# A change to a kernel

A Trainium2 kernel in Tile for eight cores. Each change is traced through the code before it is run; then its result is given, and at the end why.

## The inputs

From the reference program:

~~~python
kernel_name = 'mk_seq_preln_d1_jaxref_r8_a874c9'
~~~

The reference program's inputs, by name, type and shape, before any split over the cores:

~~~text
L0_attn_x: bfloat16 [4, 1024, 128]
L0_attn_Wq: bfloat16 [128, 128]
L0_attn_bq: bfloat16 [128]
L0_attn_Wk: bfloat16 [128, 128]
L0_attn_bk: bfloat16 [128]
L0_attn_Wv: bfloat16 [128, 128]
L0_attn_bv: bfloat16 [128]
L0_attn_Wo: bfloat16 [128, 128]
L0_attn_bo: bfloat16 [128]
L0_ffn_Wqkv: bfloat16 [6, 128, 3072]
L0_ffn_q_scale: bfloat16 [6, 64]
L0_ffn_k_scale: bfloat16 [6, 64]
L0_ffn_Wo: bfloat16 [6, 1024, 128]
L0_ffn_ln_g: bfloat16 [6, 128]
L0_ffn_ln_b: bfloat16 [6, 128]
L0_ffn_W1: bfloat16 [6, 128, 682]
L0_ffn_b1: bfloat16 [6, 682]
L0_ffn_W2: bfloat16 [6, 341, 128]
L0_ffn_b2: bfloat16 [6, 128]
~~~

## The kernel

This version passes the check below.

~~~python
import math
import ml_dtypes
import numpy as np
import concourse.bass as bass
from concourse import mybir
AF = mybir.ActivationFunctionType
ALU = mybir.AluOpType
BF = mybir.dt.bfloat16
F32 = mybir.dt.float32
DEPTH = 6
T = 512
HALO = 33
NEG = -1.0e30
def input_shard_spec():
    return {"L0_attn_x": (("core_a", "core_b"), None, None)}
def _consts():
    p = np.arange(128)
    ident = np.eye(128)
    cen = np.eye(128) - 1.0 / 128
    ones = np.full((128, 128), 1.0 / 128)
    bd32 = (p[:, None] // 32 == p[None, :] // 32).astype(np.float64)
    bd8 = (p[:, None] // 8 == p[None, :] // 8).astype(np.float64)
    rk = p % 32
    c = np.arange(64)
    pat = np.where(c[None, :] < 32, rk[:, None] >= c[None, :], rk[:, None] <= c[None, :] - 32)
    pat = np.where(pat, 0.0, NEG)
    half = np.arange(0, 64, 2, dtype=np.float32)
    inv_freq = 1.0 / 10000.0 ** (half / 64)
    base = (half + 0.4 * 64) / (1.4 * 64)
    t = np.arange(-32, 512, dtype=np.float64)
    ang = t[None, :] * inv_freq.astype(np.float64)[:, None]
    sc = base.astype(np.float64)[:, None] ** ((t[None, :] - 240) / 16.0)
    rep = lambda a: np.tile(a, (4, 1))
    sel = (p[:, None] // 32 == np.arange(32)[None, :] % 4).astype(np.float64)
    bsel = np.zeros((128, 4, 128))
    for sl in range(4):
        for hh in range(4):
            bsel[32 * sl + hh, sl, 32 * hh:32 * hh + 32] = 1.0
    bsel = bsel.reshape(128, 512)
    cq, sq = rep(np.cos(ang) * sc)[:, 32:], rep(np.sin(ang) * sc)[:, 32:]
    ck, sk = rep(np.cos(ang) / sc), rep(np.sin(ang) / sc)
    seg = lambda q, k: np.concatenate([q[:, :32], k[:, :64], q[:, 32:256], k[:, 64:288], q[:, 256:], k[:, 288:]], 1)
    ct, st = seg(cq, ck), seg(sq, sk)
    parts = dict(ident=ident, cen=cen, ones=ones, bd32=bd32, bd8=bd8, pat=pat, sel=sel, bsel=bsel, ct=ct, st=st)
    offs, cur = {}, 0
    for k, v in parts.items():
        offs[k] = (cur, v.shape[1])
        cur += v.shape[1]
    return np.concatenate(list(parts.values()), 1).astype(ml_dtypes.bfloat16), offs
def kernel(tc, ins, outs):
    nc = tc.nc
    PSUM = bass.MemoryType.PSUM
    carr, coff = _consts()
    cdram = nc.inline_tensor(np.ascontiguousarray(carr), name="kconsts")
    fm = np.zeros((2, 128, 33), np.float32)
    fm[0, :, 1:] = NEG
    fm[1, :, 0] = 1.0
    fdram = nc.inline_tensor(fm, name="kflags")
    half_s = nc.sync.snap(nc.sync.partition_id() % 2)
    half_v = nc.vector.snap(nc.vector.partition_id() % 2)
    slot_v = nc.vector.snap(nc.vector.partition_id() // 2 * 2)
    x = ins["L0_attn_x"]
    out = outs[0]
    from contextlib import ExitStack
    with ExitStack() as es:
        pool = lambda name, bufs, **kw: es.enter_context(tc.tile_pool(name=name, bufs=bufs, **kw))
        cp = pool("const", 1)
        wp = pool("weights", 1)
        sp = pool("work", 1)
        s2 = pool("work2", 2)
        ps = pool("psum", 1, space=PSUM)
        flg = cp.tile([128, 33], F32, name="flg")
        nc.sync.dma_start(out=flg[:], in_=fdram[bass.ds(half_s, 1), :, :].rearrange("o p c -> p (o c)"))
        cst = cp.tile([128, carr.shape[1]], BF, name="cst")
        nsm = coff["ct"][0]
        nc.scalar.dma_start(out=cst[:, :nsm], in_=cdram[:, :nsm])
        xtok = sp.tile([128, 8, 128], BF, name="xtok", tag="xtok")
        for i in range(2):
            nc.sync.dma_start(out=xtok[:, 4 * i:4 * i + 4], in_=x[0, 512 * i:512 * i + 512, :].rearrange("(b p) c -> p b c", p=128))
        watt = cp.tile([128, 4, 128], BF, name="watt")
        for i, n in enumerate("qkvo"):
            nc.gpsimd.dma_start(out=watt[:, i], in_=ins["L0_attn_W" + n][:, :])
        batt = cp.tile([1, 4, 128], BF, name="batt")
        for i, n in enumerate("qkvo"):
            nc.scalar.dma_start(out=batt[:, i], in_=ins["L0_attn_b" + n][:].unsqueeze(0))
        nc.scalar.dma_start(out=cst[:, nsm:], in_=cdram[:, nsm:])
        C = {k: cst[:, o:o + n] for k, (o, n) in coff.items()}
        rows = cp.tile([6, 64 * 2 + 128 * 3 + 682], BF, name="rows")
        ro, cur = {}, 0
        for k in ("q_scale", "k_scale", "ln_g", "ln_b", "b2", "b1"):
            n = ins["L0_ffn_" + k].shape[1]
            nc.gpsimd.dma_start(out=rows[:, cur:cur + n], in_=ins["L0_ffn_" + k][:, :])
            ro[k] = cur
            cur += n
        WQ, WO, W1, W2 = [], [], [], []
        def load_wq(l):
            wq = wp.tile([128, 3072], BF, name="wq", tag="wq", bufs=3)
            for tg in range(8):
                wsrc = ins["L0_ffn_Wqkv"][l][:, 256 * tg:256 * tg + 256].rearrange("p (h u i) -> p u h i", h=4, u=2)
                wdst = wq[:, 256 * tg:256 * tg + 256].rearrange("p (u h i) -> p u h i", h=4, u=2)
                for u in range(2):
                    nc.sync.dma_start(out=wdst[:, u], in_=wsrc[:, u])
            nc.sync.dma_start(out=wq[:, 2048:3072], in_=ins["L0_ffn_Wqkv"][l][:, 2048:3072])
            return wq
        for l in range(DEPTH):
            WQ.append(load_wq(l))
            wo = wp.tile([128, 8, 128], BF, name=f"wo{l}")
            w1 = wp.tile([128, 682], BF, name=f"w1_{l}")
            w2 = wp.tile([128, 3, 128], BF, name=f"w2_{l}")
            nc.sync.dma_start(out=wo[:], in_=ins["L0_ffn_Wo"][l].rearrange("(c p) o -> p c o", p=128))
            nc.sync.dma_start(out=w1[:], in_=ins["L0_ffn_W1"][l])
            nc.sync.dma_start(out=w2[:, 0:2], in_=ins["L0_ffn_W2"][l, 0:256].rearrange("(c p) o -> p c o", p=128))
            nc.sync.dma_start(out=w2[0:85, 2], in_=ins["L0_ffn_W2"][l, 256:341])
            WO.append(wo); W1.append(w1); W2.append(w2)
        bk = lambda name="pq", n=512, bufs=2: ps.tile([128, n], F32, name=name, tag=name, bufs=bufs)
        act = nc.scalar.activation
        epsb = cp.tile([128, 1], F32, name="epsb")
        nc.vector.memset(epsb[:], 1e-5)
        rbias = cp.tile([128, 1], F32, name="rbias")
        nc.vector.memset(rbias[:], 15.0 * math.log(2.0))
        onesr = cp.tile([1, 128], BF, name="onesr")
        nc.vector.memset(onesr[:], 1.0)
        vec = cp.tile([128, 64], F32, name="vec")
        vps = bk()
        vo = {}
        cur = 0
        I6 = C["ident"][0:6, 0:6]
        for k in ("q_scale", "k_scale"):
            for u in range(2):
                src = rows[:, ro[k] + 32 * u:ro[k] + 32 * u + 32].unsqueeze(1).to_broadcast([6, 4, 32])
                rep = s2.tile([6, 4, 32], BF, name="rep", tag="rep")
                nc.vector.tensor_copy(rep[:], src)
                nc.tensor.matmul(vps[:, cur:cur + 6], rep[:].rearrange("p h i -> p (h i)"), I6, start=True, stop=True)
                vo[k, u] = cur
                cur += 6
        for k in ("ln_g", "ln_b", "b2"):
            nc.tensor.matmul(vps[:, cur:cur + 6], rows[:, ro[k]:ro[k] + 128], I6, start=True, stop=True)
            vo[k] = cur
            cur += 6
        nc.vector.tensor_copy(vec[:, 0:cur], vps[:, 0:cur])
        b1c = cp.tile([128, 36], F32, name="b1c")
        CH = [(0, 128), (128, 128), (256, 85)]
        vps2 = bk()
        for g in range(2):
            for c, (o, n) in enumerate(CH):
                i = 6 * (3 * g + c)
                nc.tensor.matmul(vps2[0:n, i:i + 6], rows[:, ro["b1"] + 341 * g + o:ro["b1"] + 341 * g + o + n], I6, start=True, stop=True)
                nc.vector.tensor_copy(b1c[0:n, i:i + 6], vps2[0:n, i:i + 6])
        vps3 = bk()
        for i in range(4):
            nc.tensor.matmul(vps3[:, i:i + 1], batt[:, i], C["ident"][0:1, 0:1], start=True, stop=True)
        bvec = cp.tile([128, 4], F32, name="bvec")
        nc.vector.tensor_copy(bvec[:], vps3[:, 0:4])
        wT = cp.tile([128, 4, 128], BF, name="wT")
        for i in range(4):
            tp = ps.tile([128, 128], BF, name="tp", tag="lp", bufs=1)
            nc.tensor.transpose(tp[:], watt[:, i], C["ident"])
            nc.scalar.copy(wT[:, i], tp[:])
        ACT_SETS = {"cur": None, "prev": []}
        def dep(a, b):
            tc.add_manual_dep(a.ins, b.ins.name, mybir.DependencyInfo(mybir.DependencyClass.NoSync, mybir.DependencyReason.DATA), reason="act table order")
        def use_set(name):
            p = nc.scalar.preload_act_table_set(name)
            for i in ACT_SETS["prev"]:
                dep(p, i)
            ACT_SETS["cur"], ACT_SETS["prev"] = p, []
        def tact(*a, **k):
            i = nc.scalar.activation(*a, **k)
            dep(i, ACT_SETS["cur"])
            ACT_SETS["prev"].append(i)
            return i
        use_set("natural_log_exp_and_others")
        mhalf = cp.tile([128, 1], F32, name="mhalf")
        nc.vector.memset(mhalf[:], -0.5)
        def layernorm_stats(c_ps, n, name, dt=F32):
            sq = s2.tile([128, 512], BF, name="ln_sq", tag="ln_sq", bufs=1)
            act(sq[:, :n], c_ps, AF.Square)
            v_ps = ps.tile([128, 512], F32, name="ln_v", tag="lp", bufs=1)
            nc.tensor.matmul(v_ps[:, :n], C["ones"], sq[:, :n], start=True, stop=True)
            rs = s2.tile([128, 512], F32, name="ln_r", tag="ln_r", bufs=1)
            tact(rs[:, :n], v_ps[:, :n], AF.Ln, bias=epsb[:])
            if dt == BF:
                rb = s2.tile([128, 320], BF, name="ln_rb", tag="ln_rb")
                tact(rb[:, :n], rs[:, :n], AF.Exp, scale=-0.5)
                return rb
            tact(rs[:, :n], rs[:, :n], AF.Exp, scale=-0.5)
            return rs
        xT = sp.tile([128, 64 + 1024], BF, name="xT")
        xn = sp.tile([128, 64 + 1024], BF, name="xn")
        nc.vector.memset(xT[:, 0:64], 0.0)
        nc.vector.memset(xn[:, 0:64], 0.0)
        for i in range(2):
            tp = ps.tile([128, 512], BF, name="tp4", tag="s", bufs=1)
            for j in range(4):
                nc.tensor.transpose(tp[:, 128 * j:128 * j + 128], xtok[:, 4 * i + j], C["ident"])
            xs_ = xT[:, 64 + 512 * i:64 + 512 * i + 512]
            nc.vector.tensor_copy(xs_, tp[:])
            c_ps = bk()
            nc.tensor.matmul(c_ps[:], C["cen"], xs_, start=True, stop=True)
            rs = layernorm_stats(c_ps[:], 512, "x")
            nc.vector.tensor_tensor(xn[:, 64 + 512 * i:64 + 512 * i + 512], c_ps[:], rs[:], op=ALU.mult)
        NQ = 576
        xo = sp.tile([128, NQ], BF, name="xo")
        xq = sp.tile([128, NQ], BF, name="xq")
        off_v = half_v * 512
        nc.vector.tensor_copy(xq[:], xn[:, bass.ds(off_v, NQ)])
        nc.vector.tensor_copy(xo[:], xT[:, bass.ds(off_v, NQ)])
        ksb = sp.tile([128, 8, 128], BF, name="ksb", tag="ksb")
        vsb = sp.tile([128, 8, 130], BF, name="vsb")
        nc.vector.memset(vsb[:, :, 128:130], 1.0)
        for i in range(2):
            kp = bk()
            vp = bk()
            for j in range(4):
                blk = xn[:, 64 + 128 * (4 * i + j):64 + 128 * (4 * i + j) + 128]
                nc.tensor.matmul(kp[:, 128 * j:128 * j + 128], blk, wT[:, 1], start=True, stop=False)
                nc.tensor.matmul(kp[:, 128 * j:128 * j + 128], onesr[:], batt[:, 1], start=False, stop=True)
                nc.tensor.matmul(vp[:, 128 * j:128 * j + 128], blk, wT[:, 2], start=True, stop=False)
                nc.tensor.matmul(vp[:, 128 * j:128 * j + 128], onesr[:], batt[:, 2], start=False, stop=True)
            ke = s2.tile([128, 512], F32, name="ke", tag="ke", bufs=1)
            kr = s2.tile([128, 512], F32, name="kr", tag="kr", bufs=1)
            nc.vector.tensor_scalar(ke[:], kp[:], 0.0, None, op0=ALU.min)
            act(kr[:], kp[:], AF.Relu)
            tact(ke[:], ke[:], AF.Exp)
            nc.vector.tensor_tensor(ksb[:, 4 * i:4 * i + 4].rearrange("p b c -> p (b c)"), ke[:], kr[:], op=ALU.add)
            nc.vector.tensor_copy(vsb[:, 4 * i:4 * i + 4, 0:128], vp[:].rearrange("p (b c) -> p b c", b=4))
        kv = ps.tile([128, 130], F32, name="kv", tag="lp", bufs=1)
        for b in range(8):
            nc.tensor.matmul(kv[:], ksb[:, b], vsb[:, b], start=(b == 0), stop=(b == 7))
        kvm = sp.tile([128, 128], BF, name="kvm")
        ksm = sp.tile([128, 128], BF, name="ksm")
        ksum = sp.tile([128, 1], F32, name="ksum")
        nc.vector.tensor_tensor(kvm[:], kv[:, 0:128], C["bd8"], op=ALU.mult)
        nc.vector.tensor_copy(ksum[:], kv[:, 128:129])
        nc.vector.tensor_scalar(ksm[:], C["bd8"], ksum[:], None, op0=ALU.mult)
        x2 = sp.tile([128, NQ], F32, name="x2")
        XA0 = XA = sp.tile([128, 225], F32, name="XA0")
        XB0 = XB = sp.tile([128, 320], F32, name="XB0")
        for (o, n) in ((64, 512), (0, 64)):
            qp = bk()
            nc.tensor.matmul(qp[:, :n], wT[:, 0], xq[:, o:o + n], start=True, stop=True)
            qe = s2.tile([128, 512], F32, name="ke", tag="ke", bufs=1)
            qr = s2.tile([128, 512], F32, name="kr", tag="kr", bufs=1)
            nc.vector.tensor_scalar(qe[:, :n], qp[:, :n], bvec[:, 0:1], 0.0, op0=ALU.add, op1=ALU.min)
            act(qr[:, :n], qp[:, :n], AF.Relu, bias=bvec[:, 0:1])
            q1 = s2.tile([128, 512], BF, name="q1", tag="q1", bufs=1)
            tact(qe[:, :n], qe[:, :n], AF.Exp)
            nc.vector.tensor_tensor(q1[:, :n], qe[:, :n], qr[:, :n], op=ALU.add)
            num = bk()
            den = ps.tile([128, 512], F32, name="den", tag="lp", bufs=1)
            nc.tensor.matmul(num[:, :n], kvm[:], q1[:, :n], start=True, stop=True)
            nc.tensor.matmul(den[:, :n], ksm[:], q1[:, :n], start=True, stop=True)
            dcl = s2.tile([128, 512], F32, name="ke", tag="ke", bufs=1)
            nc.vector.tensor_scalar(dcl[:, :n], den[:, :n], 1e-6, None, op0=ALU.max)
            rc = s2.tile([128, 512], F32, name="kr", tag="kr", bufs=1)
            tact(rc[:, :n], dcl[:, :n], AF.Ln)
            tact(rc[:, :n], rc[:, :n], AF.Exp, scale=-1.0)
            at = s2.tile([128, 512], BF, name="q1", tag="q1", bufs=1)
            nc.vector.tensor_tensor(at[:, :n], num[:, :n], rc[:, :n], op=ALU.mult)
            op_ = bk()
            nc.tensor.matmul(op_[:, :n], wT[:, 3], at[:, :n], start=True, stop=True)
            nc.vector.scalar_tensor_tensor(x2[:, o:o + n], op_[:, :n], bvec[:, 3:4], xo[:, o:o + n], op0=ALU.add, op1=ALU.add)
            x2b = s2.tile([128, 512], BF, name="q1", tag="q1", bufs=1)
            nc.scalar.copy(x2b[:, :n], x2[:, o:o + n])
            m_ps = bk()
            nc.tensor.matmul(m_ps[:, :n], C["ones"], x2b[:, :n], start=True, stop=True)
            xc = s2.tile([128, 512], F32, name="xc", tag="xc", bufs=1)
            nc.vector.tensor_tensor(xc[:, :n], x2[:, o:o + n], m_ps[:, :n], op=ALU.subtract)
            rs = layernorm_stats(xc[:, :n], n, "x2")
            if n == 512:
                nc.vector.tensor_tensor(XA[:], xc[:, 31:256], rs[:, 31:256], op=ALU.mult)
                nc.vector.tensor_tensor(XB[:, 64:320], xc[:, 256:512], rs[:, 256:512], op=ALU.mult)
                nc.vector.tensor_tensor(XB[:, 33:64], xc[:, 0:31], rs[:, 0:31], op=ALU.mult)
            else:
                nc.vector.tensor_tensor(XB[:, 0:33], xc[:, 31:64], rs[:, 31:64], op=ALU.mult)
        flag = flg[:, 0:1]
        firstm = cp.tile([128, 32], BF, name="firstm")
        nc.vector.tensor_copy(firstm[:], flg[:, 1:33])
        fmask = cp.tile([128, 64], F32, name="fmask")
        nc.vector.memset(fmask[:], 1.0)
        nc.vector.tensor_scalar(fmask[0:64, 0:32], fmask[0:64, 0:32], flg[0:64, 0:1], None, op0=ALU.mult)
        nc.vector.tensor_scalar(fmask[64:128, 0:33], fmask[64:128, 0:33], flg[64:128, 0:1], None, op0=ALU.mult)
        def rnorm(dst, ss, P, shape):
            m = s2.tile([128] + shape, F32, name="rn", tag="rn")
            nc.vector.tensor_scalar(m[0:P], ss, 1e-24, 2.0**30, op0=ALU.max, op1=ALU.mult)
            tact(m[0:P], m[0:P], AF.Ln)
            tact(dst, m[0:P], AF.Exp, scale=-0.5, bias=rbias[0:P])
        def ffps(name, shape):
            return ps.tile([128] + shape, F32, name=name, tag="ff", bufs=1)
        def ffn_ln(l, n, xsm, name):
            c_ps = ffps("c_ps", [320])
            nc.tensor.matmul(c_ps[:, :n], C["cen"], xsm, start=True, stop=True)
            cb = s2.tile([128, 320], BF, name="cb", tag="cb", bufs=1)
            nc.vector.tensor_copy(cb[:, :n], c_ps[:, :n])
            sq = s2.tile([128, 320], BF, name="ln_sqb", tag="ln_sqb", bufs=1)
            act(sq[:, :n], cb[:, :n], AF.Square)
            v_ps = ffps("v_ps", [320])
            nc.tensor.matmul(v_ps[:, :n], C["ones"], sq[:, :n], start=True, stop=True)
            rs = s2.tile([128, 320], F32, name="ln_rf", tag="ln_rf", bufs=1)
            tact(rs[:, :n], v_ps[:, :n], AF.Ln, bias=epsb[:])
            rb = s2.tile([128, 320], BF, name="ln_rb", tag="ln_rb", bufs=1)
            tact(rb[:, :n], rs[:, :n], AF.Exp, scale=-0.5)
            t1 = s2.tile([128, 320], BF, name="t1", tag="t1", bufs=1)
            nc.vector.tensor_tensor(t1[:, :n], cb[:, :n], rb[:, :n], op=ALU.mult)
            t2 = s2.tile([128, 320], BF, name="t2", tag="t2", bufs=1)
            nc.vector.tensor_scalar(t2[:, :n], t1[:, :n], vec[:, vo["ln_g"] + l:vo["ln_g"] + l + 1],
                                    vec[:, vo["ln_b"] + l:vo["ln_b"] + l + 1], op0=ALU.mult, op1=ALU.add)
            return t2
        def ffn(l, groups, t2):
            hh = [s2.tile([128, 320], BF, name=f"h{c}", tag=f"h{c}", bufs=1) for c in range(3)]
            for (c0, c1) in groups:
                n = c1 - c0
                per = 3 if n <= 64 else 1
                for k0 in range(0, 3, per):
                    ag = ffps("ag", [per, 2, 64 if per == 3 else 256])
                    for c in range(k0, k0 + per):
                        o, kc = CH[c]
                        for w in range(2):
                            nc.tensor.matmul(ag[0:kc, c - k0, w, :n], W1[l][:, 341 * (1 - w) + o:341 * (1 - w) + o + kc], t2[:, c0:c1], start=True, stop=True)
                    for c in range(k0, k0 + per):
                        o, kc = CH[c]
                        ge = s2.tile([128, 256], BF, name="ge", tag="ge")
                        i = 6 * (3 + c) + l
                        tact(ge[0:kc, :n], ag[0:kc, c - k0, 0, :n], AF.Gelu, bias=b1c[0:kc, i:i + 1])
                        i = 6 * c + l
                        av = s2.tile([128, 256], BF, name="av", tag="av")
                        nc.vector.tensor_scalar(av[0:kc, :n], ag[0:kc, c - k0, 1, :n], b1c[0:kc, i:i + 1], None, op0=ALU.add)
                        nc.vector.tensor_tensor(hh[c][0:kc, c0:c1], av[0:kc, :n], ge[0:kc, :n], op=ALU.mult)
            f_ps = ffps("f_ps", [320])
            n = groups[-1][1]
            for c, (o, kc) in enumerate(CH):
                nc.tensor.matmul(f_ps[:, :n], W2[l][0:kc, c], hh[c][0:kc, :n], start=(c == 0), stop=(c == 2))
            return f_ps
        acc = cp.tile([128, 2, 9 * DEPTH], F32, name="acc")
        mode = {"exact": False, "n": 0}
        tiny = cp.tile([128, 1], F32, name="tiny")
        nc.vector.memset(tiny[:], 2.0**-62)
        eye = cp.tile([128, 32], BF, name="eye")
        nc.vector.tensor_tensor(eye[:], C["ident"][:, 0:32], C["ident"][:, 32:64], op=ALU.add)
        nc.vector.tensor_tensor(eye[:], eye[:], C["ident"][:, 64:96], op=ALU.add)
        nc.vector.tensor_tensor(eye[:], eye[:], C["ident"][:, 96:128], op=ALU.add)
        nbd = cp.tile([128, 128], BF, name="nbd")
        nc.vector.tensor_scalar(nbd[:], C["bd32"], -1.0, None, op0=ALU.mult)
        class St:
            pass
        def prep(l):
            S = St()
            S.l = l
            S.tc, S.ts = {}, {}
            for st, o, segs in ((0, 0, ((0, 32, "q_scale"), (32, 96, "k_scale"), (96, 320, "q_scale"), (320, 544, "k_scale"))),
                                (1, 544, ((0, 256, "q_scale"), (256, 512, "k_scale")))):
                S.tc[st] = s2.tile([128, 2, (544, 512)[st]], BF, name="tcs", tag=f"tcs{st}", bufs=1)
                S.ts[st] = s2.tile([128, 2, (544, 512)[st]], BF, name="tsn", tag=f"tsn{st}", bufs=1)
                for (c0, c1, nm) in segs:
                    sc = [vec[:, vo[nm, u] + l:vo[nm, u] + l + 1] for u in range(2)]
                    for u in range(2):
                        nc.vector.tensor_scalar(S.tc[st][:, u, c0:c1], C["ct"][:, o + c0:o + c1], sc[u], 1.0, op0=ALU.mult, op1=ALU.mult)
                        nc.vector.tensor_scalar(S.ts[st][:, u, c0:c1], C["st"][:, o + c0:o + c1], sc[1 - u], (-1.0, 1.0)[u], op0=ALU.mult, op1=ALU.mult)
            S.wv = WQ[l][:, 0:2048].rearrange("p (t g u i) -> p t g u i", t=2, g=4, u=2)
            S.wvv = WQ[l][:, 2048:3072].rearrange("p (g h d) -> p h g d", g=4, h=4)
            S.v = {0: s2.tile([128, 2, 256], BF, name="vH", tag="vH"), 1: s2.tile([128, 7, 256], BF, name="vA", tag="vA"),
                   8: s2.tile([128, 8, 256], BF, name="vB", tag="vB", bufs=1)}
            S.obA = s2.tile([128, 4, 2, 256], BF, name="obA", tag="obA", bufs=1)
            S.obB = s2.tile([128, 4, 2, 256], BF, name="obB", tag="obB", bufs=1)
            S.xm = s2.tile([128, T], F32, name="xm", tag="xm")
            S.q, S.k = {}, {}
            return S
        def shift_A(S, XA):
            S.XA = XA
            S.xsA = s2.tile([128, 224], BF, name="xsA", tag="xsA")
            nc.vector.tensor_copy(S.xsA[0:64, :], XA[0:64, 1:225])
            nc.vector.tensor_copy(S.xsA[64:128, :], XA[64:128, 0:224])
        def shift_BH(S, XB):
            S.XB = XB
            S.xsB = s2.tile([128, 256], BF, name="xsB", tag="xsB")
            S.xsH = s2.tile([128, 64], BF, name="xsH", tag="xsH")
            nc.vector.tensor_tensor(S.xsH[0:64, 0:63], XB[0:64, 1:64], fmask[0:64, 0:63], op=ALU.mult)
            nc.vector.tensor_tensor(S.xsH[64:128, :], XB[64:128, 0:64], fmask[64:128, :], op=ALU.mult)
            nc.vector.tensor_copy(S.xsH[0:64, 63:64], S.XA[0:64, 0:1])
            nc.vector.tensor_copy(S.xsB[0:64, :], XB[0:64, 64:320])
            nc.vector.tensor_copy(S.xsB[64:128, 0:1], S.XA[64:128, 224:225])
            nc.vector.tensor_copy(S.xsB[64:128, 1:256], XB[64:128, 64:319])
        def values(S, xs, col0, ws):
            vt = S.v[max(ws[0], 0)]
            for i0 in range(0, len(ws), 2):
                w2 = ws[i0:i0 + 2]
                vp = bk()
                for i in range(len(w2)):
                    c = col0 + 32 * (i0 + i)
                    for h in range(4):
                        nc.tensor.matmul(vp[32 * h:32 * h + 32, 256 * i:256 * i + 256], xs[:, c:c + 32], S.wvv[:, h], start=True, stop=True)
                nc.scalar.copy(vt[:, i0:i0 + len(w2)].rearrange("p w c -> p (w c)"), vp[:, 0:256 * len(w2)])
        def subtract_max(s_ps, nw):
            sT = s2.tile([128, 8, 2, 32], F32, name="sT", tag="xc", bufs=1)
            nc.vector.transpose(sT[:, :nw].rearrange("p w s q -> p (w s q)"), s_ps.rearrange("p w s q -> p (w s q)"))
            mx = s2.tile([128, 8], BF, name="mx", tag="mx", bufs=1)
            nc.vector.tensor_reduce(mx[:, :nw], sT[:, :nw].rearrange("p w s k -> p w (s k)"), axis=mybir.AxisListType.X, op=ALU.max)
            E = s2.tile([128, 8, 32], BF, name="E", tag="E", bufs=1)
            nc.vector.tensor_tensor(E[:, :nw], mx[:, :nw].unsqueeze(2).to_broadcast([128, nw, 32]),
                                    eye[:].unsqueeze(1).to_broadcast([128, nw, 32]), op=ALU.mult)
            for s in range(2):
                nc.tensor.matmul(s_ps[:, :, s], nbd[:], E[:, :nw], start=False, stop=True, skip_group_check=True)
        def softmax(s_ps, nw):
            if mode["exact"]:
                subtract_max(s_ps, nw)
                acc_col = lambda k: {}
            else:
                n = mode["n"]
                mode["n"] = n + 1
                acc_col = lambda k: {"accum_out": acc[:, k, n:n + 1]}
            p = s2.tile([128, 8, 2, 32], BF, name="p", tag="p")
            tact(p[:, :nw].rearrange("p w s q -> p (w s q)"), s_ps.rearrange("p w s q -> p (w s q)"), AF.Exp, scale=8.0, **acc_col(0))
            lp = ps.tile([128, 8, 32], F32, name="lp", tag="lp", bufs=1)
            for s in range(2):
                nc.tensor.matmul(lp[:, :nw], C["bd32"], p[:, :nw, s], start=(s == 0), stop=(s == 1))
            lln = s2.tile([128, 8, 32], F32, name="lln", tag="lln")
            tact(lln[:, :nw], lp[:, :nw], AF.Ln, bias=tiny[:])
            li = s2.tile([128, 8, 32], BF, name="li", tag="li")
            tact(li[:, :nw], lln[:, :nw], AF.Exp, scale=-1.0, **acc_col(1))
            pn = s2.tile([128, 8, 2, 32], BF, name="pn", tag="pn")
            nc.vector.tensor_tensor(pn[:, :nw], p[:, :nw], li[:, :nw].unsqueeze(2).to_broadcast([128, nw, 2, 32]), op=ALU.mult)
            return pn
        def project(S, st, pr):
            n = (224, 256)[st]
            xs = S.xsB if st else S.xsA
            rot, sqs = {}, {}
            for gi in range(2):
                g = 2 * pr + gi
                for t in range(2):
                    pp = ps.tile([128, 2, 256], F32, name="pq", tag="pq", bufs=2)
                    for u in range(2):
                        nc.tensor.matmul(pp[:, u, :n], S.wv[:, t, g, u], xs[:], start=True, stop=True)
                    raw = s2.tile([128, 2, 256], BF, name="raw", tag="raw")
                    nc.scalar.copy(raw[:, :, :n], pp[:, :, :n])
                    sq = s2.tile([128, 2, 256], BF, name="sqt", tag="sqt", bufs=4)
                    nc.vector.tensor_tensor(sq[:, :, :n], raw[:, :, :n], raw[:, :, :n], op=ALU.mult)
                    sqs[t, gi] = sq
                    c0 = (96 + 224 * t, 256 * t)[st]
                    A = s2.tile([128, 2, 256], BF, name="rA", tag="rA")
                    B = s2.tile([128, 2, 256], BF, name="rB", tag="rB")
                    nc.vector.tensor_tensor(A[:, :, :n], raw[:, :, :n], S.tc[st][:, :, c0:c0 + n], op=ALU.mult)
                    nc.vector.tensor_tensor(B[:, :, :n], raw[:, ::-1, :n], S.ts[st][:, :, c0:c0 + n], op=ALU.mult)
                    R = s2.tile([128, 2, 256], BF, name="rR", tag=f"rR{t}{gi}")
                    nc.gpsimd.tensor_tensor(R[:, :, :n], A[:, :, :n], B[:, :, :n], op=ALU.add)
                    rot[t, gi] = R
            ssc = ps.tile([128, 256], F32, name="ssc", tag="ss", bufs=1)
            for u in range(2):
                for t in range(2):
                    for gi in range(2):
                        sl = 2 * t + gi
                        nc.tensor.matmul(ssc[32 * sl:32 * sl + 32, :n], C["sel"], sqs[t, gi][:, u, :n], start=(u == 0), stop=(u == 1),
                                         tile_position=(0, 32 * sl))
            rc16 = s2.tile([128, 256], BF, name="rc16", tag="rc16")
            rnorm(rc16[:, :n], ssc[:, :n], 128, [n])
            for gi in range(2):
                g = 2 * pr + gi
                rbp = ps.tile([128, 2, 256], F32, name="rbp", tag="ss", bufs=1)
                for t in range(2):
                    sl = 2 * t + gi
                    nc.tensor.matmul(rbp[:, t, :n], C["bsel"][:, 128 * sl:128 * sl + 128], rc16[:, :n], start=True, stop=True)
                rb = s2.tile([128, 2, 256], BF, name="rb", tag="rb")
                nc.scalar.copy(rb[:, :, :n], rbp[:, :, :n])
                for t in range(2):
                    d = s2.tile([128, 2, 256], BF, name=f"qk{t}", tag=f"qk{t}{st}{g}", bufs=1 if t == 0 or st else 2)
                    nc.vector.tensor_tensor(d[:, :, :n], rot[t, gi][:, :, :n],
                                            rb[:, t, :n].unsqueeze(1).to_broadcast([128, 2, n]), op=ALU.mult)
                    (S.q, S.k)[t][st, g] = d
        def keys(S, g, w):
            if w < 1:
                return S.kH, g, 32 + 32 * (w + 1)
            if w < 8:
                return S.k[0, g], None, 32 * (w - 1)
            return S.k[1, g], None, 32 * (w - 8)
        def queries(S, g, w):
            if w < 1:
                return S.kH, g, 0
            if w < 8:
                return S.q[0, g], None, 32 * (w - 1)
            return S.q[1, g], None, 32 * (w - 8)
        def at(tb, P, u, n):
            t, g, c = tb
            return t[P, u, c:c + n] if g is None else t[P, g, u, c:c + n]
        def vals(S, w, P, g):
            b, o = (0, -1) if w < 1 else (1, 1) if w < 8 else (8, 8)
            return S.v[b][P, w - o, 64 * g:64 * g + 64]
        def sim(S, g, dst, kw, qw, n):
            for u in range(2):
                for h in range(4):
                    P = slice(32 * h, 32 * h + 32)
                    nc.tensor.matmul(dst(P), at(keys(S, g, kw), P, u, 32), at(queries(S, g, qw), P, u, n), start=False,
                                     stop=True, tile_position=(32 * h, 32 * h), skip_group_check=True)
        def attend(S, st, pr):
            w0, w1 = ((2, 8), (8, 16))[st]
            nw = w1 - w0
            off = (64, 0)[st]
            o_ps = ps.tile([128, 2, 2, 256], F32, name="o_ps", tag="o", bufs=1)
            firsts = {}
            for gi in range(2):
                g = 2 * pr + gi
                s_ps = ps.tile([128, 512], F32, name="s_ps", tag="s", bufs=1)
                nc.tensor.matmul(s_ps[:, 0:64 * nw], C["ident"], C["pat"].unsqueeze(1).to_broadcast([128, nw, 64]), start=True, stop=True)
                for kw in range(w0 - 1, w1):
                    c0, c1 = max(64 * (kw - w0) + 32, 0), min(64 * (kw - w0) + 96, 64 * nw)
                    sim(S, g, lambda P: s_ps[P, c0:c1], kw, max(kw, w0), c1 - c0)
                pn = softmax(s_ps[:, 0:64 * nw].rearrange("p (w s q) -> p w s q", s=2, q=32), nw)
                pnf = pn[:].rearrange("p w s q -> p (w s q)")
                for kw in range(w0 - 1, w1):
                    c0, c1 = max(64 * (kw - w0) + 32, 0), min(64 * (kw - w0) + 96, 64 * nw)
                    q0 = off + max(32 * (kw - w0), 0)
                    for h in range(4):
                        P = slice(32 * h, 32 * h + 32)
                        D = slice(64 * (h % 2), 64 * (h % 2) + 64)
                        st_ = kw == w0 - 1 and gi == 0
                        i = nc.tensor.matmul(o_ps[D, h // 2, gi, q0:q0 + (c1 - c0)], vals(S, kw, P, g),
                                             pnf[P, c0:c1], start=st_, stop=True,
                                             tile_position=(32 * h, 64 * (h % 2)), skip_group_check=True)
                        if st_:
                            firsts[h] = i
                        elif kw == w0 - 1:
                            dep(i, firsts[h])
            ob = (S.obA, S.obB)[st]
            nc.vector.tensor_copy(ob[:, 2 * pr:2 * pr + 2, 0, off:256], o_ps[:, 0, :, off:256])
            nc.scalar.copy(ob[:, 2 * pr:2 * pr + 2, 1, off:256], o_ps[:, 1, :, off:256])
        def head_qk(S):
            values(S, S.xsH, 0, [-1, 0])
            raw = s2.tile([128, 4, 2, 96], BF, name="hraw", tag="hraw", bufs=1)
            for t, xs, c0, n in ((1, S.xsH[:, 0:64], 32, 64), (0, S.xsH[:, 32:64], 0, 32)):
                hp = ps.tile([128, 4, 2, n], F32, name="hp", tag="pq", bufs=2)
                for g in range(4):
                    for u in range(2):
                        nc.tensor.matmul(hp[:, g, u], S.wv[:, t, g, u], xs, start=True, stop=True)
                nc.scalar.copy(raw[:, :, :, c0:c0 + n], hp[:])
            sq = s2.tile([128, 4, 2, 96], BF, name="hsq", tag="hsq", bufs=1)
            nc.vector.tensor_tensor(sq[:], raw[:], raw[:], op=ALU.mult)
            ssh = ps.tile([128, 4, 96], F32, name="ssh", tag="ss", bufs=1)
            for u in range(2):
                nc.tensor.matmul(ssh[:], C["bd32"], sq[:, :, u], start=(u == 0), stop=(u == 1))
            rbh = s2.tile([128, 4, 96], BF, name="rbh", tag="rbh", bufs=1)
            rnorm(rbh[:], ssh[:], 128, [4, 96])
            A = s2.tile([128, 4, 2, 96], BF, name="hA", tag="hA", bufs=1)
            B = s2.tile([128, 4, 2, 96], BF, name="hB", tag="hB", bufs=1)
            for u in range(2):
                bc = lambda a: a[:, u, 0:96].unsqueeze(1).to_broadcast([128, 4, 96])
                nc.vector.tensor_tensor(A[:, :, u], raw[:, :, u], bc(S.tc[0]), op=ALU.mult)
                nc.vector.tensor_tensor(B[:, :, u], raw[:, :, 1 - u], bc(S.ts[0]), op=ALU.mult)
            nc.vector.tensor_tensor(A[:], A[:], B[:], op=ALU.add)
            S.kH = s2.tile([128, 4, 2, 96], BF, name="kH", tag="kH", bufs=1)
            nc.vector.tensor_tensor(S.kH[:], A[:], rbh[:].unsqueeze(2).to_broadcast([128, 4, 2, 96]), op=ALU.mult)
        def head_attend(S):
            s_ps = ps.tile([128, 4, 2, 2, 32], F32, name="s_ps", tag="s", bufs=1)
            nc.tensor.matmul(s_ps[:].rearrange("p g w s q -> p (g w s q)"), C["ident"], C["pat"].unsqueeze(1).to_broadcast([128, 8, 64]), start=True, stop=True)
            nc.tensor.matmul(s_ps[:, :, 0, 0], C["ident"], firstm[:].unsqueeze(1).to_broadcast([128, 4, 32]), start=False, stop=True, skip_group_check=True)
            for g in range(4):
                for w in range(2):
                    for s in range(2):
                        sim(S, g, lambda P: s_ps[P, g, w, s], w - 1 + s, w, 32)
            pn = softmax(s_ps[:].rearrange("p g w s q -> p (g w) s q"), 8)
            o_ps = ps.tile([128, 2, 512], F32, name="o_ps", tag="o", bufs=1)
            oh = o_ps[:, :, 0:256].rearrange("p a (g c) -> p a g c", g=4)
            firsts = {}
            for g in range(4):
                for w in range(2):
                    for s in range(2):
                        for h in range(4):
                            P = slice(32 * h, 32 * h + 32)
                            D = slice(64 * (h % 2), 64 * (h % 2) + 64)
                            st_ = g == 0 and w == 0 and s == 0
                            i = nc.tensor.matmul(oh[D, h // 2, g, 32 * w:32 * w + 32], vals(S, w - 1 + s, P, g),
                                                 pn[P, 2 * g + w, s], start=st_, stop=True,
                                                 tile_position=(32 * h, 64 * (h % 2)), skip_group_check=True)
                            if st_:
                                firsts[h] = i
                            elif s == 0:
                                dep(i, firsts[h])
            for a in range(2):
                nc.vector.tensor_copy(S.obA[:, :, a, 0:64], oh[:, a])
        def wo(S, st):
            y = ps.tile([128, 512], F32, name="y", tag="ff", bufs=1)
            ob = (S.obA, S.obB)[st]
            for c in range(8):
                nc.tensor.matmul(y[:, 0:256], WO[S.l][:, c], ob[:, c // 2, c % 2], start=(c == 0), stop=(c == 7))
            if st == 0:
                nc.vector.tensor_tensor(S.xm[:, 31:256], y[:, 31:256], S.XA[:], op=ALU.add)
                nc.vector.tensor_tensor(S.xm[:, 0:31], y[:, 0:31], S.XB[:, 33:64], op=ALU.add)
            else:
                nc.vector.tensor_tensor(S.xm[:, 256:512], y[:, 0:256], S.XB[:, 64:320], op=ALU.add)
        def exchange(S):
            mine = s2.tile([128, 35], BF, name="mine", tag="mine")
            S.every = s2.tile([128, 8, 35], BF, name="every", tag="every")
            nc.vector.tensor_copy(mine[:, 0:34], S.xm[:, T - 34:T])
            if S.l + 1 == DEPTH and not mode["exact"]:
                ok = s2.tile([128, 2, 9 * DEPTH], F32, name="ok", tag="ok", bufs=1)
                for k, lim in ((0, 2.0**60), (1, 2.0**48)):
                    nc.vector.tensor_scalar(ok[:, k], acc[:, k], lim, None, op0=ALU.is_le)
                nc.vector.tensor_reduce(mine[:, 34:35], ok[:].rearrange("p k n -> p (k n)"), axis=mybir.AxisListType.X, op=ALU.min)
            else:
                nc.vector.memset(mine[:, 34:35], 1.0)
            with tc.collective(replica_groups=[list(range(8))], shared_outs=[S.every[:]], sems=1) as cc:
                (recv,) = cc.sems
                cc.remote_dma_broadcast_einops(S.every[:], mine[:], remote_sem=recv, repeat="R p f -> S p R f")
                cc.wait_inc(recv, 16, acquire=[S.every[:]])
        def ffn_A(S):
            l, xm = S.l, S.xm
            xg = s2.tile([128, 225], BF, name="xgA", tag="xgA")
            nc.vector.tensor_copy(xg[0:64, :], xm[0:64, 31:256])
            nc.vector.tensor_copy(xg[64:128, :], xm[64:128, 30:255])
            t2 = ffn_ln(l, 225, xg[:], "A")
            use_set("gelu_and_others")
            f = ffn(l, [(0, 225)], t2)
            Xn = s2.tile([128, 225], F32, name="XA", tag="XA")
            b2 = vec[:, vo["b2"] + l:vo["b2"] + l + 1]
            nc.vector.scalar_tensor_tensor(Xn[:], f[:, 0:225], b2, xm[:, 31:256], op0=ALU.add, op1=ALU.add)
            use_set("natural_log_exp_and_others")
            return Xn
        def ffn_BH(S):
            l, xm = S.l, S.xm
            xg = s2.tile([128, 320], BF, name="xgB", tag="xgB")
            xh = s2.tile([128, 64], F32, name="xh", tag="xh")
            nc.vector.tensor_copy(xg[0:64, 64:320], xm[0:64, 256:512])
            nc.vector.tensor_copy(xg[64:128, 64:320], xm[64:128, 255:511])
            nc.vector.tensor_copy(xg[0:64, 33:64], xm[0:64, 0:31])
            nc.vector.tensor_copy(xg[64:128, 34:64], xm[64:128, 0:30])
            nc.vector.tensor_copy(xh[:, 33:64], xm[:, 0:31])
            ev = S.every[:, bass.ds(slot_v, 1), 0:34].rearrange("p o f -> p (o f)")
            xmh = s2.tile([128, 34], BF, name="xmh", tag="xmh")
            nc.vector.tensor_scalar(xmh[:], ev, flag, None, op0=ALU.mult)
            nc.vector.tensor_copy(xg[0:64, 0:33], xmh[0:64, 1:34])
            nc.vector.tensor_copy(xg[64:128, 0:34], xmh[64:128, 0:34])
            nc.vector.tensor_copy(xh[:, 0:33], xmh[:, 1:34])
            t2 = ffn_ln(l, 320, xg[:], "B")
            use_set("gelu_and_others")
            f = ffn(l, [(0, 64), (64, 320)], t2)
            use_set("natural_log_exp_and_others")
            Xn = s2.tile([128, 320], F32, name="XB", tag="XB")
            b2 = vec[:, vo["b2"] + l:vo["b2"] + l + 1]
            nc.vector.scalar_tensor_tensor(Xn[:, 0:64], f[:, 0:64], b2, xh[:], op0=ALU.add, op1=ALU.add)
            nc.vector.scalar_tensor_tensor(Xn[:, 64:320], f[:, 64:320], b2, xm[:, 256:512], op0=ALU.add, op1=ALU.add)
            return Xn
        HP = tc.high_priority
        def transformer(XA, XB):
            S = prep(0)
            shift_A(S, XA)
            shift_BH(S, XB)
            P = None
            project(S, 0, 0)
            values(S, S.xsA, 0, list(range(1, 8)))
            project(S, 0, 1)
            for l in range(DEPTH):
                last = l + 1 == DEPTH
                if P is not None:
                    with HP():
                        shift_BH(S, ffn_BH(P))
                attend(S, 0, 0)
                project(S, 1, 0)
                values(S, S.xsB, 0, list(range(8, 16)))
                head_qk(S)
                attend(S, 0, 1)
                head_attend(S)
                with HP():
                    wo(S, 0)
                project(S, 1, 1)
                if not last:
                    N = prep(l + 1)
                with HP():
                    XA = ffn_A(S)
                    if not last:
                        shift_A(N, XA)
                attend(S, 1, 0)
                if not last:
                    project(N, 0, 0)
                    values(N, N.xsA, 0, list(range(1, 8)))
                attend(S, 1, 1)
                with HP():
                    wo(S, 1)
                    exchange(S)
                if not last:
                    project(N, 0, 1)
                    P, S = S, N
            XB = ffn_BH(S)
            fin = sp.tile([128, T], BF, name="fin", tag="xtok")
            nc.vector.tensor_tensor(fin[:, 31:256], XA[:], x2[:, 95:320], op=ALU.add)
            nc.vector.tensor_tensor(fin[:, 256:512], XB[:, 64:320], x2[:, 320:576], op=ALU.add)
            nc.vector.tensor_tensor(fin[:, 0:31], XB[:, 33:64], x2[:, 64:95], op=ALU.add)
            tp = ps.tile([128, 4, 128], BF, name="tpo", tag="s", bufs=1)
            for j in range(4):
                nc.tensor.transpose(tp[:, j], fin[:, 128 * j:128 * j + 128], C["ident"])
            mineo = sp.tile([128, 512], BF, name="mineo", tag="ksb")
            nc.scalar.copy(mineo[:], tp[:].rearrange("p j c -> p (j c)"))
            allo = sp.tile([128, 8, 512], BF, name="allo", tag="allo")
            with tc.collective(replica_groups=[list(range(8))], shared_outs=[allo[:]], sems=1) as cc:
                (recv,) = cc.sems
                cc.remote_dma_broadcast_einops(allo[:], mineo[:], remote_sem=recv, repeat="R p f -> S p R f")
                cc.wait_inc(recv, 16, acquire=[allo[:]])
            of = out.rearrange("b (h j p) c -> p (b h) j c", h=2, j=4)
            for r in range(8):
                eng = (nc.sync, nc.scalar)[r % 2]
                eng.dma_start(out=of[:, r], in_=allo[:, r].rearrange("p (j c) -> p j c", j=4))
            return S
        S = transformer(XA0, XB0)
        okp = ps.tile([1, 8], F32, name="okp", tag="ff", bufs=1)
        nc.tensor.matmul(okp[:], C["ones"][:, 0:1], S.every[:, :, 34], start=True, stop=True)
        okn = sp.tile([1, 1], F32, name="okn")
        nc.vector.tensor_reduce(okn[:], okp[:], axis=mybir.AxisListType.X, op=ALU.min)
        bad = sp.tile([1, 1], mybir.dt.int32, name="bad")
        nc.vector.tensor_scalar(bad[:], okn[:], 0.999, None, op0=ALU.is_lt)
        redo = nc.values_load(bad[0:1, 0:1], min_val=0, max_val=1)
        with tc.If(redo > 0):
            mode["exact"] = True
            ACT_SETS["cur"], ACT_SETS["prev"] = None, []
            use_set("natural_log_exp_and_others")
            WQ[:] = [load_wq(l) for l in range(DEPTH)]
            transformer(XA0, XB0)
~~~

## The check

Each version is built for the chip and then run in the instruction-level simulator with its race detector on. The run must end, and the outputs must be finite and agree with the reference within bounds. A version can fail by a data race, a semaphore race, a deadlock, NaN or inf, wrong values, a read of memory that it has not written, or a refusal by the build. The simulator fills memory that was never written with NaN and refuses most reads of bytes that still belong to an earlier tile. Tile gives a tile its slot at its first write; tiles of one tag take their slots in the order in which the code first writes them, while other ready work may be reordered; a deadlock over slots is found when the kernel is built.

## Change 1, to the kernel above

~~~diff
--- before.py
+++ after.py
@@ -413,12 +413,8 @@
             lp = ps.tile([128, 8, 32], F32, name="lp", tag="lp", bufs=1)
             for s in range(2):
                 nc.tensor.matmul(lp[:, :nw], C["bd32"], p[:, :nw, s], start=(s == 0), stop=(s == 1))
-            lln = s2.tile([128, 8, 32], F32, name="lln", tag="lln")
-            tact(lln[:, :nw], lp[:, :nw], AF.Ln, bias=tiny[:])
-            li = s2.tile([128, 8, 32], BF, name="li", tag="li")
-            tact(li[:, :nw], lln[:, :nw], AF.Exp, scale=-1.0, **acc_col(1))
             pn = s2.tile([128, 8, 2, 32], BF, name="pn", tag="pn")
-            nc.vector.tensor_tensor(pn[:, :nw], p[:, :nw], li[:, :nw].unsqueeze(2).to_broadcast([128, nw, 2, 32]), op=ALU.mult)
+            nc.vector.tensor_tensor(pn[:, :nw], p[:, :nw], lp[:, :nw].unsqueeze(2).to_broadcast([128, nw, 2, 32]), op=ALU.divide)
             return pn
         def project(S, st, pr):
             n = (224, 256)[st]
@@ -647,13 +643,13 @@
             project(S, 0, 1)
             for l in range(DEPTH):
                 last = l + 1 == DEPTH
+                attend(S, 0, 0)
                 if P is not None:
                     with HP():
                         shift_BH(S, ffn_BH(P))
-                attend(S, 0, 0)
+                head_qk(S)
                 project(S, 1, 0)
                 values(S, S.xsB, 0, list(range(8, 16)))
-                head_qk(S)
                 attend(S, 0, 1)
                 head_attend(S)
                 with HP():
@@ -661,11 +657,11 @@
                 project(S, 1, 1)
                 if not last:
                     N = prep(l + 1)
+                attend(S, 1, 0)
                 with HP():
                     XA = ffn_A(S)
                     if not last:
                         shift_A(N, XA)
-                attend(S, 1, 0)
                 if not last:
                     project(N, 0, 0)
                     values(N, N.xsA, 0, list(range(1, 8)))
~~~

### Trace

1. The diff, in order.
   - Hunk 1, in `softmax`: the tiles `lln` and `li` go, with two ScalarE calls. The second carried `**acc_col(1)`. `pn` now comes from one VectorE divide of `p` (SBUF, bf16) by `lp` (PSUM, tag `lp`, bufs 1).
   - Hunk 2, in `transformer`: `attend(S, 0, 0)` moves ahead of `shift_BH(S, ffn_BH(P))`, and `head_qk(S)` moves ahead of `project(S, 1, 0)`.
   - Hunk 3: `attend(S, 1, 0)` moves ahead of `ffn_A(S)`.

2. Is the new divide legal for its operands? `p[:, :nw]` is `[128, nw, 2, 32]`. `lp[:, :nw].unsqueeze(2)` broadcasts `[128, nw, 32]` to the same shape. The largest `nw` is 8, so `lp` holds 8·32·4 = 1024 bytes, inside one 2 KiB bank. The Trainium skill's PSUM page allows VectorE at most one tensor input from PSUM. Only `lp` is in PSUM, `p` and `pn` being SBUF. The Trainium skill does not list `divide` as a two-tensor op, though its VectorE page names a hardware DIVIDE ALU operation. No printed line refuses it.

3. Can the divide meet 0/0, now that `bias=tiny[:]` is gone? `pat` is 0 on the diagonal: for s=0, `rk >= c` holds at `rk == c`, and for s=1, `rk <= c - 32` holds at `rk == c - 32`. Every query therefore keeps at least its own key in the s=1 half. `firstm` masks only `[:, :, 0, 0]`, the previous window. Scores come from normalised q and k, scaled by 8. A zero sum would need an underflow of every kept key, which nothing here forces.

4. Who relied on the removed instructions? `acc_col = lambda k: {"accum_out": acc[:, k, n:n + 1]}`. With k=0 the call on `p` still writes `acc[:, 0, n]`. With k=1 the only caller was the removed `tact(li..., **acc_col(1))`.
   - Columns: each layer calls `softmax` twice in each of four `attend` calls and once in `head_attend`, so 9 per layer and n = 0..53 over 6 layers. `acc` is `[128, 2, 54]`.
   - First call, n=0: `acc[:, 0, 0]` written, `acc[:, 1, 0]` not. Middle, n=27: the same. Last, n=53: the same.
   - The allocation `acc = cp.tile([128, 2, 9 * DEPTH], F32, name="acc")` has no memset after it, unlike `tiny`, `fmask` or `epsb`.

5. Is the k=1 half still read? In `exchange`, when `S.l + 1 == DEPTH and not mode["exact"]`, the loop `for k, lim in ((0, 2.0**60), (1, 2.0**48))` runs `nc.vector.tensor_scalar(ok[:, k], acc[:, k], lim, ...)`. The diff leaves this alone. At layer 5 of the first pass it reads `acc[:, 1]`, 54 fp32 columns on 128 partitions that nothing has written. `exchange` is reached once per layer, and the condition holds at l=5. The read is unconditional.

6. Could the value pass harmlessly? The bytes hold NaN, and a NaN compared `is_le` would likely give 0, making `ok` fail and sending the kernel into the exact pass, which might give right numbers. The read itself is still of memory never written, which the check counts as a failure whatever follows.

7. Hunk 2's moved reads. `attend(S, 0, 0)` covers kw = 1..7. `keys` returns `S.k[0, g]` and `vals` picks `S.v[1]`, made by `project(S, 0, 0)` and `values(S, S.xsA, ...)` before the layer, or in the preceding layer as N. It writes `obA` columns 64 up only, so `kH` and `xsH` are not needed. `head_qk(S)` reads `S.xsH`, set by `shift_BH`, which stands before it; in layer 0 the call before the loop supplies it. `head_qk` precedes both uses of `kH`.

8. Hunk 3. `attend(S, 1, 0)` covers kw = 7..15 and groups 0 and 1: `S.k[0, g]`, `S.k[1, g]`, `S.q[1, g]` from `project(S, 1, 0)`, and `S.v[8]` from `values`. All precede it. Its tags `s`, `lp`, `o` are not the `ff` tag that `ffn_A` takes, and `use_set("gelu_and_others")` is ordered after the recorded `prev` activations, which now include this `attend`. No slot cycle appears.

9. Ranking. The moves and the divide show no failure. The certain fault is the read of `acc[:, 1]` in the last layer's `exchange`, on every schedule. The forecast is a failure by an uninitialised read; a report in terms of the NaN found there is the nearest alternative.

Verdict before the run: it reads memory that it has not written, or goes out of bounds (chance of passing: 4 in 100).

### Result

The version read memory that it had not written, or went out of bounds.

~~~text
concourse.bass_interp.WorkerFailure: Worker process crashed during simulation: 1 (exit code 1), 2 (exit code 1), 3 (exit code 1), 4 (exit code 1), 5 (exit code 1), 6 (exit code 1), 7 (exit code 1), 8 (exit code 1)
Worker 1 raised RuntimeError: Attempt to read data for sbuf tensor acc_544 (id: 90) accessed memory that's uninitialized
(The other workers' errors are in this exception's `raised`, and on stderr.)
~~~

## Trying a fix

Steps 4 and 5 already found this: the message's `acc_544` is the tile `acc`, whose half `acc[:, 1]` lost its only writer in `softmax` yet is read in `exchange`. A repair must supply real row-sum data there, since a memset would empty the guard. The smallest sum per call, taken from `lp`, does so.

~~~diff
--- before.py
+++ after.py
@@ -414,4 +414,6 @@
             for s in range(2):
                 nc.tensor.matmul(lp[:, :nw], C["bd32"], p[:, :nw, s], start=(s == 0), stop=(s == 1))
+            if not mode["exact"]:
+                nc.vector.tensor_reduce(acc[:, 1, n:n + 1], lp[:, :nw].rearrange("p w q -> p (w q)"), axis=mybir.AxisListType.X, op=ALU.min)
             pn = s2.tile([128, 8, 2, 32], BF, name="pn", tag="pn")
             nc.vector.tensor_tensor(pn[:, :nw], p[:, :nw], lp[:, :nw].unsqueeze(2).to_broadcast([128, nw, 2, 32]), op=ALU.divide)
@@ -587,6 +589,6 @@
             if S.l + 1 == DEPTH and not mode["exact"]:
                 ok = s2.tile([128, 2, 9 * DEPTH], F32, name="ok", tag="ok", bufs=1)
-                for k, lim in ((0, 2.0**60), (1, 2.0**48)):
-                    nc.vector.tensor_scalar(ok[:, k], acc[:, k], lim, None, op0=ALU.is_le)
+                for k, sgn, lim in ((0, 1.0, 2.0**60), (1, -1.0, -2.0**-40)):
+                    nc.vector.tensor_scalar(ok[:, k], acc[:, k], sgn, lim, op0=ALU.mult, op1=ALU.is_le)
                 nc.vector.tensor_reduce(mine[:, 34:35], ok[:].rearrange("p k n -> p (k n)"), axis=mybir.AxisListType.X, op=ALU.min)
             else:
~~~

All 54 columns of `acc[:, 1]` are now written before `exchange` reads them. A call has at most 8·32 = 256 sums, so a minimum of at least 2^-40 keeps the sum of reciprocals within the old 2^48. The guard is no looser, though it may choose the exact pass sooner. The reduce adds one more reader of `lp` and no tile. The first fault may have hidden trouble in the divide or the moved calls, which seems unlikely. Chance of passing: 87 in 100.

The patched version stopped with an error in the simulator.

~~~text
concourse.bass_interp.WorkerFailure: Worker process crashed during simulation: 1 (exit code 1), 2 (exit code 1), 3 (exit code 1), 4 (exit code 1), 5 (exit code 1), 6 (exit code 1), 7 (exit code 1), 8 (exit code 1)
Worker 1 raised NotImplementedError: DVE TensorTensor out=[dt.bfloat16@pn_867_set:[[512, 128], [1, 384]]] in=[dt.bfloat16@p_861_set:[[512, 128], [1, 384]], dt.float32@lp_863_set:[[256, 128], [32, 6], [0, 2], [1, 32]]] op=AluOpType.divide  update:S[DVE_88]+=2 layer=timed_kernel: divide has no VectorE implementation on trn2 (neuron-cc rejects it); use GpSimd
(The other workers' errors are in this exception's `raised`, and on stderr.)
~~~

### A second try, on top of the first

The first fault is no longer reported; another that it hid now shows, in a line the first patch left alone. The message names a `TensorTensor` writing `pn` in bf16 from `p` and the float32 `lp`, with `op=AluOpType.divide`: the last line of `softmax`. Its 384 elements are 6·2·32, so `nw` is 6, as in `attend(S, 0, 0)`. VectorE has no such operation on trn2, so step 2 fell short there. The GpSimd that the message offers could not read `lp` where it is, since by the Trainium skill's page PSUM — Partial Sum Buffer it cannot touch PSUM. A repair that keeps to the change's aim can supply the quotient on VectorE without the two ScalarE calls that the change removed. `nc.vector.reciprocal` of `lp` into an SBUF tile, then a multiply, does that. No other printed line uses `ALU.divide`.

~~~diff
--- before.py
+++ after.py
@@ -417,5 +417,7 @@
                 nc.vector.tensor_reduce(acc[:, 1, n:n + 1], lp[:, :nw].rearrange("p w q -> p (w q)"), axis=mybir.AxisListType.X, op=ALU.min)
             pn = s2.tile([128, 8, 2, 32], BF, name="pn", tag="pn")
-            nc.vector.tensor_tensor(pn[:, :nw], p[:, :nw], lp[:, :nw].unsqueeze(2).to_broadcast([128, nw, 2, 32]), op=ALU.divide)
+            li = s2.tile([128, 8, 32], F32, name="li", tag="li")
+            nc.vector.reciprocal(li[:, :nw], lp[:, :nw])
+            nc.vector.tensor_tensor(pn[:, :nw], p[:, :nw], li[:, :nw].unsqueeze(2).to_broadcast([128, nw, 2, 32]), op=ALU.mult)
             return pn
         def project(S, st, pr):
~~~

The refused operation is gone, and the multiply has the shape of the one in the passing kernel. The float32 `li` takes 2·1024 bytes per partition, less than the removed `lln` and old `li` with 2·1024 + 2·512. A zero row sum would give inf. What remains is the moved calls, which the simulator has hardly reached, and a race or a wrong value there. Chance of passing: 87 in 100.

The patched version passed the check.

The run confirms that `lp` can feed both the minimum and `nc.vector.reciprocal`, and that the moved calls stand; nothing was run on a chip. The patch cures both faults and keeps the two ScalarE calls out, but gives up the single divide. The 2^-40 bound may choose the exact pass sooner, and whether the run took that pass is not shown. `tiny` and its memset now have no reader and could go.

## Why change 1 failed

The rule for the first fault is the check's own: most reads must find bytes that the kernel wrote, and wrote through the tile that is read. In the kernel before the change, the activation carrying `**acc_col(1)` wrote them for the same `is_le` lines.

The second fault has a separate rule, which the simulator's second message gives: `divide` has no VectorE implementation on trn2. The message reports it for a two-tensor instruction, the only form tried here. The passing kernel kept to it by forming the reciprocal on ScalarE, as Ln and then Exp with scale -1.0, and multiplying on VectorE.

On a chip the read would return leftover bytes. They would decide column 34 of `mine`, and so have a say in whether `redo` runs the exact pass: the guard on the reciprocal sums would be arbitrary. Whether outputs would come out wrong is not run. By the same message neuron-cc rejects the divide, so the version would have to lose it before it could meet that read on a chip.

The trace in hindsight. The forecast named the first fault, and the trace missed the second. Step 4 decided the first, by asking who else used the removed activation, and step 5 followed the orphaned half to its reader. The counts of step 4 hold: 2 calls in each of 4 `attend` calls plus 1 in `head_attend` is 9 per layer, 54 in 6 layers.

Step 2 passed the divide because the VectorE page names a hardware DIVIDE ALU operation and no printed line refuses it. The build let it through, but the simulator refused it once the `acc` read was mended, so step 9's finding that the divide shows no failure is wrong. The `acc` read stands in the code after every divide of the first pass, yet it was reported first. With its writer gone, the k=1 comparison had no `softmax` result to wait for, so Tile was likely free to place it early; the schedule is not shown. A datapath operation that serves one instruction is no evidence that another instruction offers it.

Step 3 rests on a guess about underflow. The pass shows finite outputs on the drawn inputs, with the sums now inverted without `tiny`, and no more than that. Step 6's "would likely give 0" is untested. Step 8 leaves out one operand: for kw = 7 `vals` picks `S.v[1]`, not `S.v[8]`; it too is made earlier, so the conclusion stands. The patched version keeps every moved call of hunks 2 and 3 and passes, which bears out steps 7 and 8 on their order and slots.

To carry over. When a rewrite removes an instruction, list its side outputs, such as an `accum_out`, and search for every later reader of those bytes. Then ask of the instruction that replaces it whether that engine implements the operation in that form: a first failure elsewhere can stop the run before the new instruction is reached.
